# Raw Bass four-stage software pipeline over 16 sequences for a pre-norm transformer block: layer norm, attention with split-bf16 scores, and an fp8-rounded linear layer, all with hand-placed semaphores

A Trainium2 kernel in raw Bass, reviewed for correctness before it was run.

## The reference

~~~python
import numpy as np
import jax
import jax.numpy as jnp
def _softmax(x, axis=-1):
    return jax.nn.softmax(x, axis=axis)
def _gelu(x):
    return jax.nn.gelu(x, approximate=True)
def _silu(x):
    return jax.nn.silu(x)
def _sigmoid(x):
    return jax.nn.sigmoid(x)
def _layernorm(x, axis=-1, eps=1e-05):
    m = jnp.mean(x, axis=axis, keepdims=True)
    v = jnp.var(x, axis=axis, keepdims=True)
    return (x - m) / jnp.sqrt(v + eps)
def _scatter_add(tgt, idx, src, axis=0):
    return tgt.at[idx].add(src)
def _segment_sum(src, seg, n):
    return jax.ops.segment_sum(src, seg, n)
kernel_name = 'mk_seq_preln_d1_jaxref_r4_85e362'
def setup_inputs(seed: int=0):
    np.random.seed(seed)
    _w = jnp.asarray
    def _L0_attn_setup():
        import jax, jax.numpy as jnp
        import numpy as np
        B, S, D, H = (2, 512, 256, 16)
        HD = D // H
        key = jax.random.key(seed)
        ks = jax.random.split(key, 5)
        return {'x': jax.random.normal(ks[0], (B, S, D), dtype=jnp.float32), 'qkv_w': jax.random.normal(ks[1], (3 * D, D), dtype=jnp.float32) * (1.0 / np.sqrt(D)), 'qkv_b': jax.random.normal(ks[2], (3 * D,), dtype=jnp.float32) * 0.02, 'proj_w': jax.random.normal(ks[3], (D, D), dtype=jnp.float32) * (1.0 / np.sqrt(D)), 'proj_b': jax.random.normal(ks[4], (D,), dtype=jnp.float32) * 0.02}
    _L0_attn_in = _L0_attn_setup()
    def _L0_ffn_setup():
        import jax, jax.numpy as jnp
        import numpy as np
        FP8_MAX = 448.0
        key = jax.random.key(seed)
        k_x, k_w, k_b = jax.random.split(key, 3)
        B, S, IN, OUT = (4, 2048, 256, 256)
        x = jax.random.normal(k_x, (B, S, IN), dtype=jnp.float32)
        w_fp32 = jax.random.normal(k_w, (OUT, IN), dtype=jnp.float32)
        weight_fp8 = w_fp32.astype(jnp.float8_e4m3fn).astype(jnp.float32)
        bias = jax.random.normal(k_b, (OUT,), dtype=jnp.float32)
        input_scale = jnp.ones((1,), dtype=jnp.float32)
        weight_scale = jnp.ones((1,), dtype=jnp.float32)
        return {'x': x, 'weight_fp8': weight_fp8, 'bias': bias, 'input_scale': input_scale, 'weight_scale': weight_scale}
    _L0_ffn_in = _L0_ffn_setup()
    _d = {'L0_attn_x': _L0_attn_in['x'], 'L0_attn_qkv_w': _L0_attn_in['qkv_w'], 'L0_attn_qkv_b': _L0_attn_in['qkv_b'], 'L0_attn_proj_w': _L0_attn_in['proj_w'], 'L0_attn_proj_b': _L0_attn_in['proj_b'], 'L0_ffn_weight_fp8': _L0_ffn_in['weight_fp8'], 'L0_ffn_bias': _L0_ffn_in['bias'], 'L0_ffn_input_scale': _L0_ffn_in['input_scale'], 'L0_ffn_weight_scale': _L0_ffn_in['weight_scale']}
    _x0 = _d['L0_attn_x']
    _d['L0_attn_x'] = jax.random.normal(jax.random.fold_in(jax.random.key(seed), 1), (16, 512, 256), dtype=_x0.dtype)
    del _x0
    return _d
def reference(L0_attn_x, L0_attn_qkv_w, L0_attn_qkv_b, L0_attn_proj_w, L0_attn_proj_b, L0_ffn_weight_fp8, L0_ffn_bias, L0_ffn_input_scale, L0_ffn_weight_scale):
    def _L0_attn_ref(x, qkv_w, qkv_b, proj_w, proj_b):
        import jax, jax.numpy as jnp
        import numpy as np
        B, S, D, H = (2, 512, 256, 16)
        HD = D // H
        b, s, d = x.shape
        qkv = jnp.einsum('bsd,ed->bse', x, qkv_w) + qkv_b
        qkv = qkv.reshape(b, s, 3, H, HD)
        q = jnp.transpose(qkv[:, :, 0], (0, 2, 1, 3))
        k = jnp.transpose(qkv[:, :, 1], (0, 2, 1, 3))
        v = jnp.transpose(qkv[:, :, 2], (0, 2, 1, 3))
        scale = 1.0 / jnp.sqrt(jnp.asarray(HD, dtype=x.dtype))
        scores = jnp.einsum('bhqe,bhke->bhqk', q, k) * scale
        attn = jax.nn.softmax(scores, axis=-1)
        out = jnp.einsum('bhqk,bhke->bhqe', attn, v)
        out = jnp.transpose(out, (0, 2, 1, 3)).reshape(b, s, d)
        out = jnp.einsum('bsd,ed->bse', out, proj_w) + proj_b
        return out
    def _L0_ffn_ref(x, weight_fp8, bias, input_scale, weight_scale):
        import jax, jax.numpy as jnp
        import numpy as np
        FP8_MAX = 448.0
        x_q = jnp.clip(x / input_scale, -FP8_MAX, FP8_MAX)
        x_dq = x_q.astype(jnp.float8_e4m3fn).astype(x.dtype) * input_scale
        w_dq = weight_fp8 * weight_scale
        out = jnp.einsum('bsi,oi->bso', x_dq, w_dq) + bias
        return out
    x = L0_attn_x
    x = x + _L0_attn_ref(_layernorm(x, axis=-1), L0_attn_qkv_w, L0_attn_qkv_b, L0_attn_proj_w, L0_attn_proj_b)
    x = x + _L0_ffn_ref(_layernorm(x, axis=-1), L0_ffn_weight_fp8, L0_ffn_bias, L0_ffn_input_scale, L0_ffn_weight_scale)
    return x
_drawn_inputs = setup_inputs
def setup_inputs(seed=0):
    import zlib
    import numpy as np
    out = dict(_drawn_inputs(seed))
    spreads = {}
    factors = {}
    for name, (base, spread) in spreads.items():
        noise = np.random.default_rng([zlib.crc32(name.encode()), seed]).standard_normal(out[name].shape)
        drawn = base * np.exp(spread * noise) if base else spread * noise
        out[name] = jnp.asarray(drawn.astype(out[name].dtype))
    for name, factor in factors.items():
        out[name] = (out[name] * factor).astype(out[name].dtype)
    return out
~~~

## The kernel

A first version; none has passed the check yet.

The kernel runs the whole block as a pipeline of slots. In slot u, batch u is normalised and projected to q and k, batch u-1 gets its score maxima, batch u-2 its exponentials and value products, and batch u-3 its projection, second norm, fp8 rounding and linear layer. Scores keep near-fp32 accuracy by stacking six bf16 part products on 96 rows, and three further rows subtract the row maximum inside the transposed score matmul. Each slot has 32 steps, and per-engine job tables place the small jobs between the score steps; all the PE jobs among them share the single PSUM bank `ps_m`. Slots 4 to 13 run in a hardware loop, and the rest are unrolled.

~~~python
from contextlib import ExitStack
import concourse.bass as bass
from concourse import mybir
F32 = mybir.dt.float32
BF16 = mybir.dt.bfloat16
U32 = mybir.dt.uint32
ALU = mybir.AluOpType
ACT = mybir.ActivationFunctionType
AX_X = mybir.AxisListType.X
P = 128
B, S, D, H = 16, 512, 256, 16
HD = D // H
SCALE = float(HD) ** -0.5
EPS = 1e-5
NJ = S // P
NC = D // P
HT = P // HD
NT = H // HT
Q_PARTS = [0, 0, 1, 0, 2, 1]
K_PARTS = [0, 1, 0, 2, 0, 1]
KR = HD * len(Q_PARTS)
KM = KR + 3
VW = 32
FP8_MAX = 448.0
FP8_MIN_NORMAL = 2.0 ** -6
FP8_ROUND = 1.5 * 2.0 ** 20
EXPONENT = 0x7F800000
STEPS = 32
UNITS = STEPS // 4
NS = H * NJ
NSLOT = B + 3
LOOP_FROM, LOOP_TO = 4, 14
PE_JOBS = {1: ("max_t1", 2), 4: ("v0", 1), 6: ("v1", 1), 7: ("xt0", 0), 8: ("xt1", 0),
           9: ("proj0", 3), 11: ("proj1", 3), 12: ("qk0", 0), 14: ("qk1", 0), 17: ("max_t0", 1),
           19: ("qk2", 0), 21: ("qk3", 0), 24: ("xq", 3), 26: ("lin0", 3), 28: ("lin1", 3)}
ACT_JOBS = {8: [("xt0", 0)], 9: [("xt1", 0)], 13: [("qk0", 0)], 15: [("qk1", 0)],
            20: [("qk2", 0)], 22: [("qk3", 0)], 25: [("xq", 3)]}
DVE_JOBS = {0: [("ln1", 0)], 2: [("max_t1", 2)], 4: [("out3", 3)], 5: [("v0", 1)], 7: [("v1", 1)],
            10: [("proj0", 3)], 12: [("proj1", 3), ("ln2", 3)], 13: [("out0", 2), ("qk0", 0)],
            15: [("qk1", 0)], 18: [("max_t0", 1), ("round", 3)], 20: [("out1", 2), ("qk2", 0)],
            22: [("qk3", 0)], 27: [("lin0", 3)], 28: [("out2", 2)], 29: [("lin1", 3)]}
POOL_JOBS = [("ln1", 0), ("residual", 3), ("split0", 0), ("ln2", 3), ("split1", 0),
             ("linbias", 3), ("round", 3), ("split2", 0), ("split3", 0)]
SP_JOBS = [("load", -1), ("rows1", 2), ("reload", 2), ("stack0", 0), ("rows0", 1), ("store", 3),
           ("stack1", 0)]
def block_kernel(nc, x, qkv_wT, qkv_b, qk_bT, proj_wT, proj_b, lin_wT, lin_b, in_scale, w_scale, eye, out):
    x_d = x.rearrange("b (p j) d -> b p j d", j=NJ)
    out_d = out.rearrange("b (p j) d -> b p j d", j=NJ)
    with ExitStack() as ctx:
        def sb(name, shape, dt=F32):
            return ctx.enter_context(nc.sbuf_tensor(name, shape, dt))
        def ps(name, shape):
            return ctx.enter_context(nc.psum_tensor(name, shape, F32))
        def sem(name):
            return ctx.enter_context(nc.semaphore(name))
        wqkv = sb("wqkv", [P, NC, 3 * D])
        wproj = sb("wproj", [P, NC, D])
        wlin = sb("wlin", [P, NC, D])
        wlin_rest = sb("wlin_rest", [P, NC, D])
        wlin_p = sb("wlin_p", [P, 3, NC, D], BF16)
        b_qk = sb("b_qk", [P, 2 * NT])
        b_v = sb("b_v", [P, D])
        b_proj = sb("b_proj", [P, D])
        b_lin = sb("b_lin", [P, D])
        s_in = sb("s_in", [P, 1])
        s_w = sb("s_w", [P, 1])
        s_inv = sb("s_inv", [P, 1])
        ident = sb("ident", [P, P])
        ident_b = sb("ident_b", [P, P], BF16)
        half_neg = sb("half_neg", [P, NJ])
        xin = [sb(f"xin{i}", [P, NJ, D]) for i in range(2)]
        st1 = sb("st1", [P, NJ, 6])
        mv1 = sb("mv1", [P, NJ, 2])
        nm1 = sb("nm1", [P, NJ])
        ve1 = sb("ve1", [P, NJ])
        rs1 = sb("rs1", [P, NJ])
        xn = sb("xn", [P, NJ, D])
        xnT = sb("xnT", [P, NC, S])
        parts = sb("parts", [P, 2 * NT, 3, S], BF16)
        rest = sb("rest", [P, 2, S])
        qs = [sb(f"qs{i}", [P, H, S], BF16) for i in range(2)]
        ks = [sb(f"ks{i}", [P, H, S], BF16) for i in range(2)]
        vt = [sb(f"vt{i}", [P, NJ, H, VW]) for i in range(2)]
        mx = sb("mx", [P, NT, HT * NJ])
        nmax = sb("nmax", [HT * NJ, NT, 3, P], BF16)
        nmax_r = sb("nmax_r", [HT * NJ, P])
        pt = [sb(f"pt{i}", [P, 4, 2, S]) for i in range(2)]
        ot = sb("ot", [P, S // 32, 32])
        rden = sb("rden", [P, S // 32])
        on = sb("on", [P, S // 32, 32])
        oT = sb("oT", [P, NT, S])
        xres = sb("xres", [P, NJ, D])
        h = sb("h", [P, NJ, D])
        hb = sb("hb", [P, NJ, D])
        st2 = sb("st2", [P, NJ, 6])
        mv2 = sb("mv2", [P, NJ, 2])
        nm2 = sb("nm2", [P, NJ])
        ve2 = sb("ve2", [P, NJ])
        rs2 = sb("rs2", [P, NJ])
        hn = sb("hn", [P, NJ, D])
        cr = sb("cr", [P, NJ, D])
        hq = sb("hq", [P, NJ, D], BF16)
        hqT = sb("hqT", [P, NC, S], BF16)
        y = sb("y", [P, NJ, D])
        ps_t = ps("ps_t", [P, 2, 2, S])
        ps_s = ps("ps_s", [P, 2, S])
        ps_o = ps("ps_o", [P, S])
        ps_m = ps("ps_m", [P, S])
        consts = sem("consts")
        const_v = sem("const_v")
        ones = sem("ones")
        x_in = [sem(f"x_in{i}") for i in range(2)]
        xr_in = sem("xr_in")
        stacked = [[sem(f"stacked{t}{i}") for i in range(2)] for t in range(NT)]
        rows_in = [sem(f"rows_in{t}") for t in range(NT)]
        stored = sem("stored")
        xt_done = sem("xt_done")
        qk_done = sem("qk_done")
        v_done = sem("v_done")
        s_done = sem("s_done")
        mt_done = sem("mt_done")
        st_done = sem("st_done")
        pv_done = sem("pv_done")
        proj_done = sem("proj_done")
        xq_done = sem("xq_done")
        lin_done = sem("lin_done")
        xnT_ready = sem("xnT_ready")
        part1 = sem("part1")
        exp_done = sem("exp_done")
        hqT_ready = sem("hqT_ready")
        ln1_sums = sem("ln1_sums")
        ln1_mv = sem("ln1_mv")
        ln1_ready = sem("ln1_ready")
        ln2_sums = sem("ln2_sums")
        ln2_mv = sem("ln2_mv")
        ln2_ready = sem("ln2_ready")
        rest_ready = sem("rest_ready")
        v_ready = sem("v_ready")
        max_done = sem("max_done")
        nmax_split = sem("nmax_split")
        ot_ready = sem("ot_ready")
        rden_ready = sem("rden_ready")
        on_ready = sem("on_ready")
        oT_ready = sem("oT_ready")
        h_ready = sem("h_ready")
        clipped = sem("clipped")
        pow2 = sem("pow2")
        round_c = sem("round_c")
        y_ready = sem("y_ready")
        half_set = sem("half_set")
        rs1_ready = sem("rs1_ready")
        xn_ready = sem("xn_ready")
        part2 = sem("part2")
        part3 = sem("part3")
        res_ready = sem("res_ready")
        rs2_pow = sem("rs2_pow")
        rs2_ready = sem("rs2_ready")
        hn_ready = sem("hn_ready")
        hb_ready = sem("hb_ready")
        sum_c = sem("sum_c")
        hq_ready = sem("hq_ready")
        def wait(eng, s, per, b, n):
            value = b * per + n
            if isinstance(value, int) and value <= 0:
                return
            eng.wait_ge(s, value)
        def run_slots(eng, slot):
            def present(u):
                return lambda behind: 0 <= u - behind < B
            for u in range(LOOP_FROM):
                slot(u, u % 2, present(u))
            with eng.Fori(0, (LOOP_TO - LOOP_FROM) // 2) as i:
                for half in range(2):
                    slot(i * 2 + (LOOP_FROM + half), half, lambda behind: True)
            for u in range(LOOP_TO, NSLOT):
                slot(u, u % 2, present(u))
        block = ctx.enter_context(nc.Block())
        @block.sync
        def _(sp):
            sp.dma_start(xin[0][:], x_d[0]).then_inc(x_in[0], 16)
            for dst, src in ((wqkv[:], qkv_wT.rearrange("(c p) e -> p c e", p=P)),
                             (ident[:], eye), (b_qk[:], qk_bT),
                             (b_v[:], qkv_b[2 * D:3 * D].partition_broadcast(P)),
                             (wproj[:], proj_wT.rearrange("(c p) e -> p c e", p=P)),
                             (wlin[:], lin_wT.rearrange("(c p) e -> p c e", p=P)),
                             (b_proj[:], proj_b.partition_broadcast(P)),
                             (b_lin[:], lin_b.partition_broadcast(P)),
                             (s_in[:], in_scale.partition_broadcast(P)),
                             (s_w[:], w_scale.partition_broadcast(P))):
                sp.dma_start(dst, src).then_inc(consts, 16)
            def settled():
                sp.wait_ge(x_in[0], 16)
            def load(b, par):
                wait(sp, xn_ready, 1, b, -1)
                settled()
                sp.dma_start(xin[par][:], x_d[bass.ds(b, 1)].rearrange("a p j d -> (a p) j d")).then_inc(x_in[par], 16)
            def reload(b, par):
                wait(sp, h_ready, 2, b, 0)
                settled()
                sp.dma_start(xres[:], x_d[bass.ds(b, 1)].rearrange("a p j d -> (a p) j d")).then_inc(xr_in, 16)
            def stack(b, par, t):
                wait(sp, part3, 4, b, 2 * t + 2)
                wait(sp, st_done, STEPS, b, (t + 1) * STEPS // 2 - 2 * STEPS)
                for r, (pq, pk) in enumerate(zip(Q_PARTS, K_PARTS)):
                    rows = slice(HD * r, HD * (r + 1))
                    for dst, src in ((qs, parts[:, 2 * t, pq, :]), (ks, parts[:, 2 * t + 1, pk, :])):
                        sp.dma_start(dst[par][rows, HT * t:HT * (t + 1), :], src).then_inc(stacked[t][par], 16)
            def rows(b, par, t):
                wait(sp, nmax_split, 8, b, 4 * t + 4)
                for i in range(3):
                    sp.dma_start(qs[par][KR + i:KR + i + 1, HT * t:HT * (t + 1), :],
                                 nmax[:, t, i, :]).then_inc(rows_in[t], 16)
            def store(b, par):
                wait(sp, y_ready, 2, b, 2)
                settled()
                sp.dma_start(out_d[bass.ds(b, 1)].rearrange("a p j d -> (a p) j d"), y[:]).then_inc(stored, 16)
            def slot(u, par, present):
                for job, behind in SP_JOBS:
                    if not present(behind):
                        continue
                    b, bp = u - behind, (par + behind) % 2
                    if job == "load":
                        load(b, bp)
                    elif job == "reload":
                        reload(b, bp)
                    elif job == "store":
                        store(b, bp)
                    elif job[:-1] == "stack":
                        stack(b, bp, int(job[-1]))
                    else:
                        rows(b, bp, int(job[-1]))
            run_slots(sp, slot)
            sp.wait_ge(stored, 16 * B)
        @block.tensor
        def _(pe):
            def bank_free(job, b):
                if job in ("max_t0", "max_t1"):
                    wait(pe, nmax_split, 8, b, 4 * int(job[-1]) + 2)
                elif job in ("v0", "v1"):
                    wait(pe, v_ready, 2, b, int(job[-1]) + 1)
                elif job in ("xt0", "xt1"):
                    wait(pe, xnT_ready, 2, b, int(job[-1]) + 1)
                elif job in ("proj0", "proj1"):
                    wait(pe, h_ready, 2, b, int(job[-1]) + 1)
                elif job == "xq":
                    wait(pe, hqT_ready, 1, b, 1)
                elif job in ("lin0", "lin1"):
                    wait(pe, y_ready, 2, b, int(job[-1]) + 1)
                else:
                    wait(pe, rest_ready, 4, b, int(job[-1]) + 1)
            def job_xt(b, c):
                wait(pe, xn_ready, 1, b, 1)
                for j in range(NJ):
                    last = nc.tensor.transpose(ps_m[:, j * P:(j + 1) * P], xn[:, j, c * P:(c + 1) * P], ident[:])
                last.then_inc(xt_done, 1)
            def job_qk(b, n):
                if n == 0:
                    wait(pe, xnT_ready, 2, b, 2)
                first = (n % 2) * D + (n // 2) * P
                for c in range(NC):
                    last = nc.tensor.matmul(ps_m[:], wqkv[:, c, first:first + P], xnT[:, c, :],
                                            start=(c == 0), stop=(c == NC - 1))
                last.then_inc(qk_done, 1)
            def job_v(b, half):
                for j in range(2):
                    tok = slice((2 * half + j) * P, (2 * half + j + 1) * P)
                    for c in range(NC):
                        last = nc.tensor.matmul(ps_m[:, j * D:(j + 1) * D], xnT[:, c, tok], wqkv[:, c, 2 * D:3 * D],
                                                start=(c == 0), stop=(c == NC - 1))
                last.then_inc(v_done, 1)
            def job_max_t(b, t):
                wait(pe, max_done, NS, b, (t + 1) * NS // 2)
                nc.tensor.transpose(ps_m[0:HT * NJ, 0:P], mx[:, t, :], ident[:]).then_inc(mt_done, 1)
            def job_proj(b, half):
                if half == 0:
                    wait(pe, oT_ready, NT, b, NT)
                for j in range(2):
                    tok = slice((2 * half + j) * P, (2 * half + j + 1) * P)
                    for t in range(NT):
                        last = nc.tensor.matmul(ps_m[:, j * D:(j + 1) * D], oT[:, t, tok], wproj[:, t, :],
                                                start=(t == 0), stop=(t == NT - 1))
                last.then_inc(proj_done, 1)
            def job_xq(b):
                wait(pe, hq_ready, 1, b, 1)
                psb = ps_m[:].bitcast(BF16)
                for c in range(NC):
                    for j in range(NJ):
                        last = nc.tensor.transpose(psb[:, c * S + j * P:c * S + (j + 1) * P],
                                                   hq[:, j, c * P:(c + 1) * P], ident_b[:])
                last.then_inc(xq_done, 1)
            def job_lin(b, half):
                if half == 0:
                    wait(pe, hqT_ready, 1, b, 1)
                for j in range(2):
                    tok = slice((2 * half + j) * P, (2 * half + j + 1) * P)
                    for c in range(NC):
                        for part in range(3):
                            last = nc.tensor.matmul(ps_m[:, j * D:(j + 1) * D], hqT[:, c, tok], wlin_p[:, part, c, :],
                                                    start=(c == 0 and part == 0),
                                                    stop=(c == NC - 1 and part == 2))
                last.then_inc(lin_done, 1)
            def job(name, b):
                if name == "xq":
                    job_xq(b)
                elif name[:-1] == "max_t":
                    job_max_t(b, int(name[-1]))
                elif name[:-1] == "xt":
                    job_xt(b, int(name[-1]))
                elif name[:-1] == "qk":
                    job_qk(b, int(name[-1]))
                elif name[:-1] == "v":
                    job_v(b, int(name[-1]))
                elif name[:-1] == "proj":
                    job_proj(b, int(name[-1]))
                else:
                    job_lin(b, int(name[-1]))
            def scores_t(b, par, s):
                n, i = s // 4, s % 4
                t, odd, kp = n // 4, n // 2 % 2, n % 2
                head = HT * t + 2 * i + odd
                if s in (0, STEPS // 2):
                    wait(pe, rows_in[t], 48, b, 48)
                wait(pe, exp_done, STEPS, b, s - 1)
                for a in range(2):
                    keys = slice((2 * kp + a) * P, (2 * kp + a + 1) * P)
                    last = nc.tensor.matmul(ps_t[:, s % 2, a, :], ks[par][0:KM, head, keys], qs[par][0:KM, head, :],
                                            start=True, stop=True)
                last.then_inc(st_done, 1)
            def scores(b, par, s):
                head = s // 2
                if s in (0, STEPS // 2):
                    t = s // (STEPS // 2)
                    wait(pe, stacked[t][par], 96, b - par, 192)
                for j in range(2 * (s % 2), 2 * (s % 2) + 2):
                    wait(pe, max_done, NS, b, head * NJ + j - 1)
                    nc.tensor.matmul(ps_s[:, j % 2, :], qs[par][0:KR, head, j * P:(j + 1) * P],
                                     ks[par][0:KR, head, :], start=True, stop=True).then_inc(s_done, 1)
            def values(b, par, n, a):
                t, odd, kp = n // 4, n // 2 % 2, n % 2
                if a == 0:
                    if n == 0:
                        wait(pe, v_ready, 2, b, 2)
                    wait(pe, exp_done, STEPS, b, 4 * n + 4)
                    if kp == 0:
                        wait(pe, ot_ready, 4, b, n // 2)
                for i in range(4):
                    head = HT * t + 2 * i + odd
                    last = nc.tensor.matmul(ps_o[32 * i:32 * i + VW, :], vt[par][:, 2 * kp + a, head, :],
                                            pt[n % 2][:, i, a, :], start=(kp == 0 and a == 0),
                                            stop=(kp == 1 and a == 1))
                if a == 1:
                    last.then_inc(pv_done, 1)
            before = [None]
            def slot(u, par, present):
                for s in range(STEPS):
                    if present(2):
                        scores_t(u - 2, par, s)
                    name, behind = PE_JOBS.get(s, (None, 0))
                    if name and present(behind):
                        if before[0]:
                            prev, slots_ago, prev_behind = before[0]
                            bank_free(prev, u - slots_ago - prev_behind)
                        job(name, u - behind)
                        before[0] = (name, 0, behind)
                    if present(1):
                        scores(u - 1, 1 - par, s)
                    if s % 2:
                        n = s // 4 - 1
                        if n >= 0 and present(2):
                            values(u - 2, par, n, s // 2 % 2)
                        if n < 0 and present(3):
                            values(u - 3, 1 - par, UNITS - 1, s // 2 % 2)
                if before[0]:
                    name, slots_ago, behind = before[0]
                    before[0] = (name, slots_ago + 1, behind)
            pe.wait_ge(consts, 160)
            pe.wait_ge(const_v, 6)
            run_slots(pe, slot)
        @block.scalar
        def _(act):
            def exps(b, s):
                n, i = s // 4, s % 4
                wait(act, st_done, STEPS, b, s + 1)
                if i == 0:
                    wait(act, pv_done, UNITS, b, n - 1)
                nc.scalar.activation(pt[n % 2][:, i, :, :], ps_t[:, s % 2, :, :], ACT.Exp,
                                     scale=SCALE).then_inc(exp_done, 1)
            def job(name, b):
                n = int(name[-1]) if name[-1].isdigit() else 0
                if name[:-1] == "xt":
                    wait(act, xt_done, 2, b, n + 1)
                    wait(act, v_done, 2, b, 0)
                    nc.scalar.copy(xnT[:, n, :], ps_m[:]).then_inc(xnT_ready, 1)
                elif name[:-1] == "qk":
                    wait(act, qk_done, 4, b, n + 1)
                    t = n // 2
                    wait_stacked(act, b, t)
                    nc.scalar.activation(parts[:, n, 0, :], ps_m[:], ACT.Identity,
                                         bias=b_qk[:, (n % 2) * NT + t:(n % 2) * NT + t + 1]).then_inc(part1, 1)
                else:
                    wait(act, xq_done, 1, b, 1)
                    wait(act, lin_done, 2, b, 0)
                    nc.scalar.copy(hqT[:].rearrange("p c n -> p (c n)"), ps_m[:].bitcast(BF16)).then_inc(hqT_ready, 1)
            parity = [0]
            def wait_stacked(eng, b, t):
                par = 1 - parity[0]
                wait(eng, stacked[t][par], 96, b - 1 - par, 192)
            def slot(u, par, present):
                parity[0] = par
                for s in range(STEPS):
                    if present(2):
                        exps(u - 2, s)
                    for name, behind in ACT_JOBS.get(s, ()):
                        if present(behind):
                            job(name, u - behind)
            act.wait_ge(consts, 160)
            run_slots(act, slot)
        @block.vector
        def _(dve):
            dve.memset(ks[0][96:KM, :, :], 1.0).then_inc(ones, 1)
            dve.memset(ks[1][96:KM, :, :], 1.0).then_inc(ones, 1)
            dve.memset(vt[0][:], 1.0).then_inc(ones, 1)
            dve.memset(vt[1][:], 1.0).then_inc(ones, 1)
            dve.memset(half_neg[:], -0.5).then_inc(half_set, 1)
            dve.wait_ge(ones, 4)
            dve.wait_ge(consts, 160)
            dve.tensor_copy(ident_b[:], ident[:]).then_inc(const_v, 1)
            dve.reciprocal(s_inv[:], s_in[:]).then_inc(const_v, 1)
            dve.tensor_scalar(wlin_rest[:], wlin[:], s_w[:, 0:1], None, ALU.mult).then_inc(const_v, 1)
            dve.wait_ge(const_v, 3)
            dve.tensor_copy(wlin_p[:, 0], wlin_rest[:]).then_inc(const_v, 1)
            dve.wait_ge(const_v, 4)
            dve.tensor_tensor(wlin[:], wlin_rest[:], wlin_p[:, 0], ALU.subtract).then_inc(const_v, 1)
            dve.wait_ge(const_v, 5)
            dve.tensor_copy(wlin_p[:, 1], wlin[:]).then_inc(ones, 1)
            dve.wait_ge(ones, 5)
            dve.tensor_tensor(wlin_p[:, 2], wlin[:], wlin_p[:, 1], ALU.subtract).then_inc(const_v, 1)
            def maxima(b, s):
                head = s // 2
                t = head // HT
                if s in (0, STEPS // 2):
                    wait(dve, mt_done, NT, b, t + 1 - NT)
                for j in range(2 * (s % 2), 2 * (s % 2) + 2):
                    wait(dve, s_done, NS, b, head * NJ + j + 1)
                    col = (head % HT) * NJ + j
                    dve.tensor_reduce(mx[:, t, col:col + 1], ps_s[:, j % 2, :], AX_X, ALU.max).then_inc(max_done, 1)
            def statistics(b, src, st, mv, nm, ve, sums, aggr, ready):
                for j in range(NJ):
                    dve.bn_stats(st[:, j, :], src[:, j, :]).then_inc(sums, 1)
                for j in range(NJ):
                    wait(dve, sums, NJ, b, j + 1)
                    dve.wait_ge(ones, 4)
                    dve.bn_aggr(mv[:, j, :], st[:, j, :]).then_inc(aggr, 1)
                wait(dve, aggr, NJ, b, NJ)
                dve.tensor_scalar(nm[:], mv[:, :, 0], -1.0, None, ALU.mult).then_inc(ready, 1)
                dve.tensor_scalar(ve[:], mv[:, :, 1], EPS, None, ALU.add).then_inc(ready, 1)
            def job(name, b, par):
                n = int(name[-1]) if name[-1].isdigit() else 0
                if name == "ln1":
                    wait(dve, x_in[par], 8, b - par, 16)
                    wait(dve, xn_ready, 1, b, 0)
                    statistics(b, xin[par], st1, mv1, nm1, ve1, ln1_sums, ln1_mv, ln1_ready)
                elif name[:-1] == "max_t":
                    wait(dve, mt_done, NT, b, n + 1)
                    wait(dve, rows_in[n], 48, b, 0)
                    mT = ps_m[0:HT * NJ, 0:P]
                    dve.tensor_scalar(nmax[:, n, 0, :], mT, -1.0, None, ALU.mult).then_inc(nmax_split, 1)
                    wait(dve, nmax_split, 8, b, 4 * n + 1)
                    dve.scalar_tensor_tensor(out=nmax_r[:], in0=mT, scalar=-1.0, in1=nmax[:, n, 0, :],
                                             op0=ALU.mult, op1=ALU.subtract).then_inc(nmax_split, 1)
                    wait(dve, nmax_split, 8, b, 4 * n + 2)
                    dve.tensor_copy(nmax[:, n, 1, :], nmax_r[:]).then_inc(nmax_split, 1)
                    wait(dve, nmax_split, 8, b, 4 * n + 3)
                    dve.tensor_tensor(nmax[:, n, 2, :], nmax_r[:], nmax[:, n, 1, :],
                                      ALU.subtract).then_inc(nmax_split, 1)
                elif name[:-1] == "v":
                    wait(dve, v_done, 2, b, n + 1)
                    wait(dve, pv_done, UNITS, b, -UNITS)
                    dve.tensor_tensor(
                        vt[par][:, 2 * n:2 * n + 2, :, 0:HD],
                        ps_m[:].rearrange("p (j h e) -> p j h e", j=2, h=H),
                        b_v[:].rearrange("p (h e) -> p h e", h=H).unsqueeze(1).to_broadcast([P, 2, H, HD]),
                        ALU.add).then_inc(v_ready, 1)
                elif name[:-1] == "qk":
                    wait(dve, part1, 4, b, n + 1)
                    wait(dve, part3, 4, b, n - 1)
                    col = (n % 2) * NT + n // 2
                    dve.scalar_tensor_tensor(out=rest[:, n % 2, :], in0=ps_m[:], scalar=b_qk[:, col:col + 1],
                                             in1=parts[:, n, 0, :], op0=ALU.add,
                                             op1=ALU.subtract).then_inc(rest_ready, 1)
                elif name[:-1] == "out":
                    wait(dve, pv_done, UNITS, b, 2 * n + 2)
                    dve.transpose(ot[:].rearrange("p a c -> p (a c)"), ps_o[:]).then_inc(ot_ready, 1)
                    wait(dve, ot_ready, 4, b, n + 1)
                    dve.reciprocal(rden[:], ot[:, :, HD]).then_inc(rden_ready, 1)
                    wait(dve, rden_ready, 4, b, n + 1)
                    half = slice(HD * (n % 2), HD * (n % 2) + HD)
                    dve.tensor_tensor(on[:, :, half], ot[:, :, 0:HD],
                                      rden[:].unsqueeze(2).to_broadcast([P, S // 32, HD]),
                                      ALU.mult).then_inc(on_ready, 1)
                    if n % 2:
                        wait(dve, on_ready, 4, b, n + 1)
                        wait(dve, proj_done, 2, b, 0)
                        dve.transpose(oT[:, n // 2, :], on[:].rearrange("p a c -> p (a c)")).then_inc(oT_ready, 1)
                elif name[:-1] == "proj":
                    wait(dve, proj_done, 2, b, n + 1)
                    wait(dve, res_ready, 1, b, 1)
                    wait(dve, hb_ready, 1, b, 0)
                    tok = slice(2 * n, 2 * n + 2)
                    dve.tensor_tensor(h[:, tok, :].rearrange("p j d -> p (j d)"), ps_m[:],
                                      xres[:, tok, :].rearrange("p j d -> p (j d)"), ALU.add).then_inc(h_ready, 1)
                elif name == "ln2":
                    wait(dve, h_ready, 2, b, 2)
                    wait(dve, hn_ready, 1, b, 0)
                    statistics(b, h, st2, mv2, nm2, ve2, ln2_sums, ln2_mv, ln2_ready)
                elif name == "round":
                    wait(dve, hn_ready, 1, b, 1)
                    dve.tensor_scalar(hn[:], hn[:], FP8_MAX, -FP8_MAX, ALU.min, ALU.max).then_inc(clipped, 1)
                    wait(dve, clipped, 1, b, 1)
                    dve.tensor_scalar(cr[:].bitcast(U32), hn[:].bitcast(U32), EXPONENT, None,
                                      ALU.bitwise_and).then_inc(pow2, 1)
                    wait(dve, pow2, 1, b, 1)
                    dve.tensor_scalar(cr[:], cr[:], FP8_MIN_NORMAL, FP8_ROUND, ALU.max, ALU.mult).then_inc(round_c, 1)
                else:
                    wait(dve, lin_done, 2, b, n + 1)
                    wait(dve, hb_ready, 1, b, 1)
                    wait(dve, stored, 16, b, 0)
                    tok = slice(2 * n, 2 * n + 2)
                    dve.scalar_tensor_tensor(out=y[:, tok, :].rearrange("p j d -> p (j d)"), in0=ps_m[:],
                                             scalar=s_in[:, 0:1], in1=hb[:, tok, :].rearrange("p j d -> p (j d)"),
                                             op0=ALU.mult, op1=ALU.add).then_inc(y_ready, 1)
            def slot(u, par, present):
                for s in range(STEPS):
                    if present(1):
                        maxima(u - 1, s)
                    for name, behind in DVE_JOBS.get(s, ()):
                        if present(behind):
                            job(name, u - behind, (par + behind) % 2)
            run_slots(dve, slot)
        @block.gpsimd
        def _(pool):
            def normalise(b, src, dst, nm, rs, ready):
                for j in range(NJ):
                    last = pool.tensor_scalar(dst[:, j, :], src[:, j, :], nm[:, j:j + 1], rs[:, j:j + 1],
                                              ALU.add, ALU.mult)
                last.then_inc(ready, 1)
            def settled():
                pool.wait_ge(half_set, 1)
            def job(name, b, par):
                if name == "ln1":
                    wait(pool, ln1_ready, 2, b, 2)
                    pool.tensor_tensor(rs1[:], ve1[:], half_neg[:], ALU.pow).then_inc(rs1_ready, 1)
                    wait(pool, rs1_ready, 1, b, 1)
                    wait(pool, xt_done, 2, b, 0)
                    settled()
                    normalise(b, xin[par], xn, nm1, rs1, xn_ready)
                elif name == "residual":
                    wait(pool, xr_in, 16, b, 16)
                    pool.tensor_tensor(xres[:], xres[:], b_proj[:].unsqueeze(1).to_broadcast([P, NJ, D]),
                                       ALU.add).then_inc(res_ready, 1)
                elif name[:-1] == "split":
                    n = int(name[-1])
                    wait(pool, rest_ready, 4, b, n + 1)
                    other = 1 - par
                    wait(pool, stacked[n // 2][other], 96, b - 1 - other, 192)
                    settled()
                    pool.tensor_scalar(parts[:, n, 1, :], rest[:, n % 2, :], 1.0, 0.0, ALU.mult,
                                       ALU.add).then_inc(part2, 1)
                    wait(pool, part2, 4, b, n + 1)
                    pool.tensor_tensor(parts[:, n, 2, :], rest[:, n % 2, :], parts[:, n, 1, :],
                                       ALU.subtract).then_inc(part3, 1)
                elif name == "ln2":
                    wait(pool, ln2_ready, 2, b, 2)
                    pool.tensor_tensor(rs2[:], ve2[:], half_neg[:], ALU.pow).then_inc(rs2_pow, 1)
                    wait(pool, rs2_pow, 1, b, 1)
                    settled()
                    pool.tensor_scalar(rs2[:], rs2[:], s_inv[:, 0:1], 0.0, ALU.mult, ALU.add).then_inc(rs2_ready, 1)
                    wait(pool, rs2_ready, 1, b, 1)
                    settled()
                    normalise(b, h, hn, nm2, rs2, hn_ready)
                elif name == "linbias":
                    wait(pool, h_ready, 2, b, 2)
                    wait(pool, y_ready, 2, b, 0)
                    pool.tensor_tensor(hb[:], h[:], b_lin[:].unsqueeze(1).to_broadcast([P, NJ, D]),
                                       ALU.add).then_inc(hb_ready, 1)
                else:
                    wait(pool, round_c, 1, b, 1)
                    pool.tensor_tensor(hn[:], hn[:], cr[:], ALU.add).then_inc(sum_c, 1)
                    wait(pool, sum_c, 1, b, 1)
                    wait(pool, xq_done, 1, b, 0)
                    pool.tensor_tensor(hq[:], hn[:], cr[:], ALU.subtract).then_inc(hq_ready, 1)
            def slot(u, par, present):
                for name, behind in POOL_JOBS:
                    if present(behind):
                        job(name, u - behind, (par + behind) % 2)
            pool.wait_ge(half_set, 1)
            pool.wait_ge(const_v, 6)
            run_slots(pool, slot)
def kernel(L0_attn_x, L0_attn_qkv_w, L0_attn_qkv_b, L0_attn_proj_w, L0_attn_proj_b,
           L0_ffn_weight_fp8, L0_ffn_bias, L0_ffn_input_scale, L0_ffn_weight_scale):
    import numpy as np
    import concourse.bacc as bacc
    from concourse.bass_utils import run_bass_kernel_spmd
    order = np.arange(2 * D).reshape(2 * NT, HT, HD).transpose(0, 2, 1).reshape(-1)
    order = np.concatenate([order, np.arange(2 * D, 3 * D)])
    a = {k: np.asarray(v) for k, v in dict(
        x=L0_attn_x, qkv_wT=np.asarray(L0_attn_qkv_w)[order].T, qkv_b=L0_attn_qkv_b,
        qk_bT=np.asarray(L0_attn_qkv_b)[order[:2 * D]].reshape(2 * NT, P).T,
        proj_wT=np.asarray(L0_attn_proj_w).T, proj_b=L0_attn_proj_b,
        lin_wT=np.asarray(L0_ffn_weight_fp8).T, lin_b=L0_ffn_bias,
        in_scale=L0_ffn_input_scale, w_scale=L0_ffn_weight_scale,
        eye=np.eye(P, dtype=np.float32)).items()}
    nc = bacc.Bacc("TRN2", target_bir_lowering=False, num_devices=1)
    arrays = {f"in_{k}": np.ascontiguousarray(v) for k, v in a.items()}
    args = [nc.dram_tensor(k, v.shape, mybir.dt.from_np(v.dtype), kind="ExternalInput").ap()
            for k, v in arrays.items()]
    out = nc.dram_tensor("out_0", (B, S, D), F32, kind="ExternalOutput").ap()
    block_kernel(nc, *args, out)
    r = run_bass_kernel_spmd(nc, [arrays], core_ids=[0])
    return r.results[0]["out_0"]
~~~

## The check

The check is the build for the chip, then a run in the instruction-level simulator with its race detector on. The run must end, and the outputs must be finite and agree with the reference within bounds. The ways it can end:

A. it passes
B. a data race: two accesses to the same memory (SBUF, PSUM or DRAM) that nothing orders, a PSUM bank conflict among them
C. a semaphore race: a wait that different increments can meet, or an increment or clear that is not ordered with a wait and can change what the wait sees
D. deadlock or hang: instructions wait on each other for ever, whether the build finds the cycle, the simulator stops, or the run times out
E. NaN or inf turns up in an output or on the way
F. wrong values: finite, but they differ from the reference by more than the check allows
G. a read of memory that was never written or still holds another tile's data, or an access out of bounds
H. the build refuses the kernel: no space, an operand or instruction that the hardware rules do not allow, or a check of the builder such as low-precision accumulation
I. the chip stops the program with an error

## The review, before the run

**Space.** SBUF adds up to about 206 KB per partition, under the roughly 208 KiB the Trainium skill's SBUF page leaves usable. PSUM uses 4 + 2 + 1 + 1 = 8 banks.

**Layout.** The weight order puts q and k on partition `e*8 + head`, which matches both `stack` and the bias columns. `oT` lands on `head*16 + e`, matching `proj_wT`. Token order `4p + j` is kept through to the store.

**Data buffers, found ordered.**
- `xin`: `load` waits for `xn_ready` of batch b-2.
- `parts`: ACT and Pool wait for the previous batch's `stacked` count (192 per parity turn, 12 DMAs of 16).
- `qs`/`ks`: `stack` waits for `st_done` of batch b-2.
- `vt`: waits `pv_done >= 8(b-1)`.
- `nmax`: waits `rows_in`.
- `pt`: waits for unit n-2.
- `xres`: `reload` waits `h_ready >= 2b`.
- `ps_t` lags two steps behind `exp_done`, and `ps_s` lags two score matmuls, one step, behind `max_done`.

**Setup.** `const_v` reaching 6 covers the memsets, because DVE waits for `ones` at 4 first.

**Numerics.** The rounding constant `1.5 * 2**20` times the exponent gives e4m3 spacing, including subnormals. The six products and three maximum parts are sound.

**`ps_m` and program order: the place that deserves the least trust.** Before each job, PE calls `bank_free(prev, ...)`, which blocks until the previous job's bank has been read. The order within a PE step is `scores_t`, then `bank_free` and `job`, then `scores(u - 1, 1 - par, s)`. The order within a DVE step is `maxima(u - 1, s)` first, then the jobs of that step.

So a DVE job of step s runs only after PE has issued `scores` of step s. PE must therefore not wait, before its own `scores` of step s, for a DVE job listed at step s.

The tables break this rule. `PE_JOBS` has `6: ("v1", 1), 7: ("xt0", 0)`, and `DVE_JOBS` has `7: [("v1", 1)]`. Slot 1 is the first with both jobs and the maxima:
- After step 6, PE has issued `scores(0, 0..6)`, two matmuls each, so `s_done` can reach only 14.
- At PE step 7, `scores_t` is absent. The job `xt0` of batch 1 calls `bank_free("v1", 0)`, which waits for `v_ready >= 2`. Only `v0` has been evacuated, at DVE step 5, so `v_ready` is 1.
- At DVE step 7, `maxima(0, 7)` comes first. Head 3, j = 2 waits for `s_done >= 15`.
- The increment to 15 comes from `scores(0, 7)`, which PE issues after `xt0`. The second `v_ready` increment comes from job `v1`, which DVE issues after `maxima(0, 7)`.

PE waits for DVE and DVE waits for PE. The Trainium skill's PSUM page states that VectorE's queue is strictly FIFO and that TensorE matmuls start in program order, so neither engine can step past its wait.

The same shape recurs with `11: ("proj1", 3), 12: ("qk0", 0)` against the DVE `proj1` at step 12.

The other pairs are safe:
- `v0` is at PE 4, DVE 5, with the next PE job at 6.
- `proj0` is 9, 10, 11.
- `lin0` is 26, 27, 28.
- `xt0` at PE 7, ACT 8, next PE job 8 also works, because ACT's `exps` depends on `scores_t`, which precedes the job.
- `values` waits on `ot_ready` after `scores` of its step, so out0 at DVE 13 is reachable.

Slot 0 has no maxima, so it runs through. No unordered access was found before slot 1, step 7.

**Build risk.** Three things could be refused earlier: the `[128, 512]` to `[16, 8, 512]` DMA reshape, matmul outputs starting at partition 96, and `pow` on Pool. The Trainium skill's TensorE page allows output starts at 0/32/64/96, and nothing shown forbids the others.

Chances: A 2%, B 4%, C 2%, D 81%, E 1%, F 2%, G 1%, H 6%, I 1%.

Forecast: D

## The result

The version deadlocked.

~~~text
DeadlockException: Deadlock detected!
simulate(): machine quiescent with 17 timeline(s) still parked — deadlock:
  core 0 I-4187: parked on SemWait { wait: SyncWait { sync_type: semaphore, id: 113, ant_name: Some("xt_done"), wait_mode: sem_ge_imm, wait_value: Some(3), wait_reg: None }, receive_overhead_ns: 4 }
  core 0 I-5238: parked on SemWait { wait: SyncWait { sync_type: semaphore, id: 116, ant_name: Some("s_done"), wait_mode: sem_ge_imm, wait_value: Some(15), wait_reg: None }, receive_overhead_ns: 7 }
  core 0 I-5240: parked on DeviceAcquire { device: Engine { engine: DVE, component: WAIT_STAGE }, role: OTHER, parts: DeviceParts { mask: 65535, mode: 0 } }
  core 0 I-5242: parked on DeviceAcquire { device: Engine { engine: DVE, component: WAIT_STAGE }, role: OTHER, parts: DeviceParts { mask: 65535, mode: 0 } }
  core 0 I-5244: parked on DeviceAcquire { device: Engine { engine: DVE, component: WAIT_STAGE }, role: OTHER, parts: DeviceParts { mask: 65535, mode: 0 } }
  core 0 I-5246: parked on DeviceAcquire { device: Engine { engine: DVE, component: WAIT_STAGE }, role: OTHER, parts: DeviceParts { mask: 65535, mode: 0 } }
  core 0 I-5248: parked on DeviceAcquire { device: Engine { engine: DVE, component: WAIT_STAGE }, role: OTHER, parts: DeviceParts { mask: 65535, mode: 0 } }
  core 0 I-5250: parked on DeviceAcquire { device: Engine { engine: DVE, component: WAIT_STAGE }, role: OTHER, parts: DeviceParts { mask: 65535, mode: 0 } }
  core 0 I-5252: parked on DeviceAcquire { device: Engine { engine: DVE, component: WAIT_STAGE }, role: OTHER, parts: DeviceParts { mask: 65535, mode: 0 } }
  core 0 I-5254: parked on DeviceAcquire { device: Engine { engine: DVE, component: WAIT_STAGE }, role: OTHER, parts: DeviceParts { mask: 65535, mode: 0 } }
  core 0 I-5262: parked on DeviceAcquire { device: Engine { engine: DVE, component: ISSUE_QUEUE }, role: OTHER, parts: DeviceParts { mask: 65535, mode: 0 } }
  core 0 I-570: parked on SemWait { wait: SyncWait { sync_type: semaphore, id: 134, ant_name: Some("v_ready"), wait_mode: sem_ge_imm, wait_value: Some(2), wait_reg: None }, receive_overhead_ns: 12 }
  core 0 I-7678: parked on SemWait { wait: SyncWait { sync_type: semaphore, id: 133, ant_name: Some("rest_ready"), wait_mode: sem_ge_imm, wait_value: Some(5), wait_reg: None }, receive_overhead_ns: 8 }
  core 0 I-95: parked on SemWait { wait: SyncWait { sync_type: semaphore, id: 150, ant_name: Some("part3"), wait_mode: sem_ge_imm, wait_value: Some(6), wait_reg: None }, receive_overhead_ns: 0 }
  Core 0
~~~

## The repair

A later version passed the same check. Against the failing version:

~~~diff
--- before.py
+++ after.py
@@ -114,6 +114,7 @@
         stacked = [[sem(f"stacked{t}{i}") for i in range(2)] for t in range(NT)]
         rows_in = [sem(f"rows_in{t}") for t in range(NT)]
         stored = sem("stored")
+        met = sem("met")
         xt_done = sem("xt_done")
         qk_done = sem("qk_done")
         v_done = sem("v_done")
@@ -189,7 +190,7 @@
                              (s_w[:], w_scale.partition_broadcast(P))):
                 sp.dma_start(dst, src).then_inc(consts, 16)
             def settled():
-                sp.wait_ge(x_in[0], 16)
+                sp.sem_inc(met, 1)
             def load(b, par):
                 wait(sp, xn_ready, 1, b, -1)
                 settled()
@@ -200,13 +201,16 @@
                 sp.dma_start(xres[:], x_d[bass.ds(b, 1)].rearrange("a p j d -> (a p) j d")).then_inc(xr_in, 16)
             def stack(b, par, t):
                 wait(sp, part3, 4, b, 2 * t + 2)
+                settled()
                 wait(sp, st_done, STEPS, b, (t + 1) * STEPS // 2 - 2 * STEPS)
+                settled()
                 for r, (pq, pk) in enumerate(zip(Q_PARTS, K_PARTS)):
                     rows = slice(HD * r, HD * (r + 1))
                     for dst, src in ((qs, parts[:, 2 * t, pq, :]), (ks, parts[:, 2 * t + 1, pk, :])):
                         sp.dma_start(dst[par][rows, HT * t:HT * (t + 1), :], src).then_inc(stacked[t][par], 16)
             def rows(b, par, t):
                 wait(sp, nmax_split, 8, b, 4 * t + 4)
+                settled()
                 for i in range(3):
                     sp.dma_start(qs[par][KR + i:KR + i + 1, HT * t:HT * (t + 1), :],
                                  nmax[:, t, i, :]).then_inc(rows_in[t], 16)
@@ -355,6 +359,8 @@
                 for s in range(STEPS):
                     if present(2):
                         scores_t(u - 2, par, s)
+                    if present(1):
+                        scores(u - 1, 1 - par, s)
                     name, behind = PE_JOBS.get(s, (None, 0))
                     if name and present(behind):
                         if before[0]:
@@ -362,8 +368,6 @@
                             bank_free(prev, u - slots_ago - prev_behind)
                         job(name, u - behind)
                         before[0] = (name, 0, behind)
-                    if present(1):
-                        scores(u - 1, 1 - par, s)
                     if s % 2:
                         n = s // 4 - 1
                         if n >= 0 and present(2):
@@ -449,7 +453,7 @@
                     dve.bn_stats(st[:, j, :], src[:, j, :]).then_inc(sums, 1)
                 for j in range(NJ):
                     wait(dve, sums, NJ, b, j + 1)
-                    dve.wait_ge(ones, 4)
+                    dve.sem_inc(met, 1)
                     dve.bn_aggr(mv[:, j, :], st[:, j, :]).then_inc(aggr, 1)
                 wait(dve, aggr, NJ, b, NJ)
                 dve.tensor_scalar(nm[:], mv[:, :, 0], -1.0, None, ALU.mult).then_inc(ready, 1)
@@ -490,10 +494,13 @@
                                              op1=ALU.subtract).then_inc(rest_ready, 1)
                 elif name[:-1] == "out":
                     wait(dve, pv_done, UNITS, b, 2 * n + 2)
+                    wait(dve, on_ready, 4, b, n)
                     dve.transpose(ot[:].rearrange("p a c -> p (a c)"), ps_o[:]).then_inc(ot_ready, 1)
                     wait(dve, ot_ready, 4, b, n + 1)
                     dve.reciprocal(rden[:], ot[:, :, HD]).then_inc(rden_ready, 1)
                     wait(dve, rden_ready, 4, b, n + 1)
+                    if n % 2 == 0:
+                        wait(dve, oT_ready, NT, b, n // 2)
                     half = slice(HD * (n % 2), HD * (n % 2) + HD)
                     dve.tensor_tensor(on[:, :, half], ot[:, :, 0:HD],
                                       rden[:].unsqueeze(2).to_broadcast([P, S // 32, HD]),
@@ -545,7 +552,7 @@
                                               ALU.add, ALU.mult)
                 last.then_inc(ready, 1)
             def settled():
-                pool.wait_ge(half_set, 1)
+                pool.sem_inc(met, 1)
             def job(name, b, par):
                 if name == "ln1":
                     wait(pool, ln1_ready, 2, b, 2)
~~~

## Which parts matter

Each of these was run through the same check:

- the repair without its part at lines 192 to 204 (from `sp.wait_ge(x_in[0], 16)`) of the failing version: passed the check
- the repair without its part at lines 497 to 548 (from `half = slice(HD * (n % 2), HD * (n % 2) + HD)`) of the failing version: passed the check
- only the part of the repair at lines 210 to 358 (from `for i in range(3):`) of the failing version: failed with a data race ("PsumBankConflict: PSUM bank conflict (core 0): DVE READ(ps_s) and the earlier PE WRITE(ps_s) both use PSUM bank 4, partitions 0-31, and nothing orders them: the earlier instruction is PE instruction #19 and engine DVE is only synchronized with PE instructions through #17. Two engines may not access one 2048-byte PSUM bank within the same 32-partition quadrant at the same time, reads included and whether or not their bytes overlap (here partitions 0-127 on PE and 0-127 on DVE): the bank is one single-ported RAM per partition and the hardware does not arbi")
- the repair without its part at lines 365 to 366 (from `if present(1):`) of the failing version: failed with a data race ("PsumBankConflict: PSUM bank conflict (core 0): DVE READ(ps_s) and the earlier PE WRITE(ps_s) both use PSUM bank 4, partitions 0-31, and nothing orders them: the earlier instruction is PE instruction #19 and engine DVE is only synchronized with PE instructions through #17. Two engines may not access one 2048-byte PSUM bank within the same 32-partition quadrant at the same time, reads included and whether or not their bytes overlap (here partitions 0-127 on PE and 0-127 on DVE): the bank is one single-ported RAM per partition and the hardware does not arbi")
- the repair without its part at lines 452 to 493 (from `dve.wait_ge(ones, 4)`) of the failing version: failed with a data race ("RaceCondition: Single-core race (core 0) / WRITE(ot) without proper synchronization with prior op READ(ot) which is DVE instruction #1894, but this WRITE is only synchronized with DVE instructions through #1893. / Prior Instruction I-7641 : DVE TensorTensor wait:S[oT_ready]>=31 out=[dt.float32@on_set:[[512, 128], [32, 16], [1, 16]]] in=[dt.float32@ot_set:[[512, 128], [32, 16], [1, 16]], dt.float32@rden_set:[[16, 128], [1, 16], [0, 16]]] op=AluOpType.mult  update:S[on_ready]++1")
- only the part of the repair at lines 117 to 117 (from `xt_done = sem("xt_done")`) of the failing version: deadlocked, as before

## Why

The fault is the order of two calls inside a PE step, set against the order of two calls inside a DVE step.

In the PE `slot`, each step runs `scores_t`, then `bank_free(prev, u - slots_ago - prev_behind)` and `job(name, u - behind)`, and only then `scores(u - 1, 1 - par, s)`. In the DVE `slot`, each step runs `maxima(u - 1, s)` first and the jobs of that step after it. In a slot that has maxima, if PE's `bank_free` at step s waits for a DVE job listed at step s, the two cannot both advance. `PE_JOBS` has `6: ("v1", 1), 7: ("xt0", 0)` and `DVE_JOBS` has `7: [("v1", 1)]`, so step 7 is such a step.

Count slot 1, where maxima first run, for batch 0:
- PE has issued `scores` for steps 0 to 6, two increments each, so `s_done` is 14.
- PE stands at step 7 in `bank_free("v1", 0)`, ahead of `scores(0, 7)` in code order. It waits for `v_ready` 2, and only `v0` has been evacuated.
- DVE stands at step 7 in `maxima(0, 7)`, ahead of job `v1` in code order. Head 3, j = 2 needs 3*4 + 2 + 1 = 15.
- The increment to 15 lies behind PE's wait, and the second `v_ready` lies behind DVE's wait.

The log shows both: `v_ready` parked at 2 and `s_done` parked at 15. The rest is downstream:
- `xt_done` at 3 is ACT waiting for batch 1's `xt0`.
- `rest_ready` at 5 is Pool's `split0` for batch 1.
- `part3` at 6 is SP's `stack0` for batch 1.
- The `DeviceAcquire` entries are DVE instructions queued behind the stuck one.

The cure is to move `scores` ahead of the job block: one part inserts it and another deletes the old call. At step 7 PE then needs `max_done` 13 and 14 for its two matmuls, which `maxima(0, 6)` supplies. `s_done` reaches 16, DVE finishes `maxima(0, 7)` and runs `v1`, and `v_ready` becomes 2. The same move covers `proj1` at PE 11 and DVE 12 with `qk0` at PE 12, which the failing run never reached.

Two runs had the insertion without the deletion of the old call, so in them both calls remain and each step issues `scores` twice. The second call's matmuls then write `ps_s` again with nothing ordering them against DVE's read, and the check reports a bank conflict on `ps_s`. Those runs neither confirm nor deny the deadlock cure. That rests on the counting and on the full repair passing.

The repair also fixes a second fault that the deadlock hid. Without the part that adds `wait(dve, on_ready, 4, b, n)`, the check reports a race on `ot`. The prior reader waits for `oT_ready` at 31 = 2*15 + 1, which is `out2` of batch 15. The next transpose is `out3` of batch 15 in slot 18, and by then no maxima, `ln1` or `max_t1` of later batches remain, so nothing in the code makes DVE wait for that multiply before the transpose overwrites `ot`. That this is why no earlier transpose was reported is a reading of the code, not run.

Of the rest, parts were dropped one at a time, not together:
- The SP part with the changed `settled` body and the two calls in `stack` can be dropped on its own.
- So can, on its own, the part with `wait(dve, oT_ready, NT, b, n // 2)` and Pool's `settled`.
- The `met` declaration alone still deadlocks.

Two pieces were never isolated: the `settled()` in `rows`, and DVE's change from `dve.wait_ge(ones, 4)` to `dve.sem_inc(met, 1)`. The smallest repair suggested is the move of `scores` plus the `on_ready` wait (not run alone).

## On a chip

Yes. Each engine's wait can be met only by an instruction that stands behind the other engine's wait, so a chip would hang too. This rests on the code and on the Trainium skill's "Debugging Trainium Hangs", which lists an unsatisfiable set of semaphore waits as a cause of kernel hangs.

## The review in hindsight

The review was right, and the log gives its numbers: `v_ready` at 2 and `s_done` at 15.

The step that decided it was the rule it derived from the two code orders: "PE must therefore not wait, before its own `scores` of step s, for a DVE job listed at step s." It then compared `PE_JOBS` with `DVE_JOBS` and counted `s_done` up to 14.

The runs show one gap. The list "Data buffers, found ordered" leaves out, among others, `ot`, `rden` and `on`, and no other line examines how they are reused. In job `out`, the transpose into `ot` is preceded only by a wait on `pv_done`. The earlier multiply that reads `ot` signals `on_ready`. A job with odd `n` waits for that before it writes `oT`, but after an even `n` no line of job `out` made the next transpose into `ot` wait for it. Asking who orders that write after that read, in the drain slots where no maxima run, would have shown the second fault. It lay behind the deadlock, so the forecast of the first failure stands.

## What to carry to other kernels

When two in-order engines walk the same table of steps, write down the order of waits and signals inside one step for each engine. A wait placed ahead of this step's signal must never need something the other engine issues after waiting for that signal. Check every pair of adjacent table entries that share a resource, because one pair with too little spacing stops the program. A deadlock can hide later faults, so also check single-buffered scratch reused on one engine, above all in drain trips where the work that ordered it by accident is gone.
